# A change to a kernel

A Trainium2 kernel in Tile for eight cores. Each change is traced through the code before it is run; then its result is given, and at the end why.

## The inputs

From the reference program:

~~~python
kernel_name = 'mk_adaln_d1_jaxref_r8_d33931'
~~~

The reference program's inputs, by name, type and shape, before any split over the cores:

~~~text
L0_attn_x: bfloat16 [2, 1024, 256]
L0_attn_weight_qkv: bfloat16 [3072, 256]
L0_attn_weight_proj: bfloat16 [256, 2048]
L0_ffn_SU_ug: bfloat16 [256]
L0_ffn_SU_dp: bfloat16 [1024]
L0_ffn_Wscale_ug: bfloat16 [2048]
L0_ffn_Wscale_dp: bfloat16 [256]
L0_ffn_W_up: bfloat16 [1024, 256]
L0_ffn_W_gate: bfloat16 [1024, 256]
L0_ffn_W_down: bfloat16 [256, 1024]
L0_c: bfloat16 [2, 256]
L0_wmod: bfloat16 [256, 1536]
~~~

## The kernel

This version passes the check below.

~~~python
import contextlib
import numpy as np
import ml_dtypes
import concourse.bass as bass
from concourse import mybir
BF = mybir.dt.bfloat16
F32 = mybir.dt.float32
ALU = mybir.AluOpType
ACTF = mybir.ActivationFunctionType
G8 = [list(range(8))]
XB = 1
SCALE = 1.0 / float(np.sqrt(128.0))
def input_shard_spec():
    all8 = ("core_a", "core_b", "hbm")
    grp = ("core_b", "hbm")
    return {
        "L0_attn_x": ("core_a", None, None),
        "L0_c": ("core_a", None),
        "L0_attn_weight_qkv": (grp, None),
        "L0_attn_weight_proj": (None, grp),
        "L0_ffn_W_up": (all8, None),
        "L0_ffn_W_gate": (all8, None),
        "L0_ffn_W_down": (all8, None),
    }
def _hadamard(n):
    h = np.ones((1, 1), np.float32)
    while h.shape[0] < n:
        h = np.block([[h, h], [h, -h]])
    return h
def _consts():
    had = _hadamard(128)
    k = np.arange(128)
    mask = np.where(k[None, :] >= k[:, None], 3.0e38, 0.0).astype(np.float32)
    sel = np.zeros((128, 4, 128), np.float32)
    for r in range(8):
        for p in range(16):
            for blk in range(4):
                sel[r * 16 + p, blk, (blk * 16 + p) * 2 + r // 4] = 1.0
    return np.concatenate([mask, had, -had, sel.reshape(128, 512)], axis=1).astype(ml_dtypes.bfloat16)
def kernel(tc, ins, outs):
    nc = tc.nc
    out = outs[0]
    iddram = nc.inline_tensor(np.eye(128, dtype=np.float32).astype(ml_dtypes.bfloat16), name="kident")
    cdram = nc.inline_tensor(_consts(), name="kconsts")
    with contextlib.ExitStack() as es:
        cp = es.enter_context(tc.tile_pool(name="const", bufs=1))
        wk = es.enter_context(tc.tile_pool(name="work", bufs=2))
        wo = es.enter_context(tc.tile_pool(name="wo", bufs=3))
        ep = es.enter_context(tc.tile_pool(name="ep", bufs=1))
        pp = es.enter_context(tc.tile_pool(name="pp", bufs=6))
        psS = es.enter_context(tc.psum_pool(name="psS", bufs=2))
        psO = es.enter_context(tc.psum_pool(name="psO", bufs=4))
        psM = es.enter_context(tc.psum_pool(name="psM", bufs=2))
        ms = contextlib.ExitStack()
        ms.enter_context(tc.manual_schedule())
        def mps(name="m", dt=F32, w=512):
            return psM.tile([128, w], dt, name=name, tag="m")
        def sps(name="s", dt=F32, w=512):
            return psS.tile([128, w], dt, name=name, tag="s")
        def ops(name="o", dt=F32, w=258):
            return psO.tile([128, w], dt, name=name, tag="o")
        xt = cp.tile([128, 8, 256], BF, name="xt")
        xr = ins["L0_attn_x"][0].rearrange("(t p) f -> p t f", p=128)
        cc2 = cp.tile([128, 2], BF, name="cc2")
        ident = cp.tile([128, 128], BF, name="ident")
        wm = cp.tile([128, 2, 1536], BF, name="wm")
        wmr = ins["L0_wmod"].rearrange("(t p) f -> p t f", p=128)
        wq = cp.tile([128, 6, 256], BF, name="wq")
        kc = cp.tile([128, 896], BF, name="kc")
        mask = kc[:, 0:128]
        had = kc[:, 128:256]
        nhad = kc[:, 256:384]
        sel = kc[:, 384:896].rearrange("p (b t) -> p b t", b=4)
        rows = cp.tile([14, 128], BF, name="rows")
        wug = cp.tile([128, 2, 256], BF, name="wug")
        wdn = cp.tile([32, 1024], BF, name="wdn")
        wp = cp.tile([128, 2, 512], BF, name="wp")
        nc.sync.dma_start(out=xt[:, 0:2, :], in_=xr[:, 0:2, :])
        nc.sync.dma_start(out=cc2[:], in_=ins["L0_c"][0].rearrange("(t p) -> p t", p=128))
        nc.sync.dma_start(out=xt[:, 2:4, :], in_=xr[:, 2:4, :])
        nc.sync.dma_start(out=ident[:], in_=iddram[:, :])
        nc.sync.dma_start(out=wq[:], in_=ins["L0_attn_weight_qkv"].rearrange("(t p) f -> p t f", p=128))
        nc.sync.dma_start(out=wm[:, :, 0:512], in_=wmr[:, :, 0:512])
        nc.sync.dma_start(out=xt[:, 4:8, :], in_=xr[:, 4:8, :])
        nc.sync.dma_start(out=kc[:], in_=cdram[:, :])
        nc.sync.dma_start(out=wm[:, :, 512:1536], in_=wmr[:, :, 512:1536])
        nc.sync.dma_start(out=rows[0:8, :], in_=ins["L0_ffn_SU_dp"].rearrange("(t f) -> t f", f=128))
        nc.sync.dma_start(out=rows[8:10, :], in_=ins["L0_ffn_SU_ug"].rearrange("(t f) -> t f", f=128))
        nc.sync.dma_start(out=rows[10:12, :], in_=ins["L0_ffn_Wscale_dp"].rearrange("(t f) -> t f", f=128))
        pid = nc.sync.partition_id()
        ws = ins["L0_ffn_Wscale_ug"].rearrange("(u t f) -> u t f", u=2, f=128)
        nc.sync.dma_start(out=rows[12:14, :], in_=ws[:, bass.ds(pid, 1), :].rearrange("u t f -> (u t) f"))
        nc.sync.dma_start(out=wp[:], in_=ins["L0_attn_weight_proj"].rearrange("(t p) f -> p t f", p=128))
        nc.sync.dma_start(out=wug[:, 0, :], in_=ins["L0_ffn_W_up"][:, :])
        nc.sync.dma_start(out=wug[:, 1, :], in_=ins["L0_ffn_W_gate"][:, :])
        nc.sync.dma_start(out=wdn[:], in_=ins["L0_ffn_W_down"][:, :])
        wrm = cp.tile([128, 512], BF, name="wrm")
        nc.vector.memset(wrm[:], 0.0)
        tl = cp.tile([128, 1], F32, name="tl")
        nc.scalar.activation(tl[:], wrm[:, 0:1], ACTF.Tanh)
        vS = cp.tile([128, 8, 130], BF, name="vS")
        nc.vector.memset(vS[:, :, 128:130], 1.0)
        wps = mps("warm")
        def warm(n, w=512):
            for _ in range(n):
                nc.tensor.matmul(wps[:, 0:w], lhsT=wrm[:, 0:128], rhs=wrm[:, 0:w], start=True, stop=True)
        warm(9)
        stats = cp.tile([128, 8, 6], F32, name="stats")
        mv = cp.tile([128, 8, 2], F32, name="mv")
        rstd = cp.tile([128, 8], F32, name="rstd")
        ve = cp.tile([128, 8], F32, name="ve")
        nhalf = cp.tile([128, 8], F32, name="nhalf")
        nc.gpsimd.memset(nhalf[:], -0.5)
        nmr = cp.tile([128, 8], F32, name="nmr")
        xn = cp.tile([128, 8, 256], BF, name="xn")
        hT = cp.tile([128, 2, 1024], BF, name="hT")
        qT = cp.tile([128, 8, 4, 128], BF, name="qT")
        kT = cp.tile([128, 1024], BF, name="kT")
        wqT = cp.tile([128, 2, 768], BF, name="wqT")
        modT = cp.tile([128, 12], F32, name="modT")
        g1a = cp.tile([128, 2], F32, name="g1a")
        def ln_stats(j, n=2):
            for t in range(2 * j, 2 * j + n):
                nc.vector.bn_stats(stats[:, t, :], xt[:, t, :])
            for t in range(2 * j, 2 * j + n):
                nc.vector.bn_aggr(mv[:, t, :], stats[:, t, :])
            s = slice(2 * j, 2 * j + n)
            nc.vector.tensor_scalar(ve[:, s], mv[:, s, 1], 1e-5, None, ALU.add)
            nc.gpsimd.tensor_tensor(rstd[:, s], ve[:, s], nhalf[:, s], ALU.pow)
        def norm_dve(t):
            nc.vector.tensor_scalar(xn[:, t, :], xt[:, t, :], mv[:, t, 0:1], rstd[:, t:t + 1], ALU.subtract, ALU.mult)
        def norm_act(t):
            nc.vector.scalar_tensor_tensor(nmr[:, t:t + 1], mv[:, t, 0:1], -1.0, rstd[:, t:t + 1], ALU.mult, ALU.mult)
            nc.scalar.activation(xn[:, t, :], xt[:, t, :], ACTF.Identity, scale=rstd[:, t:t + 1], bias=nmr[:, t:t + 1])
        def ln_transpose(j):
            p0 = ops("xT", BF, 256)
            p1 = ops("xT", BF, 256)
            for u in range(2):
                for f, ps in ((0, p0), (1, p1)):
                    nc.tensor.transpose(ps[:, u * 128:u * 128 + 128], xn[:, 2 * j + u, f * 128:f * 128 + 128], ident[:])
            nc.scalar.activation(hT[:, 0, j * 256:j * 256 + 256], p0[:], ACTF.Identity, scale=g1a[:, 0:1], bias=modT[:, 0:1])
            nc.vector.tensor_scalar(hT[:, 1, j * 256:j * 256 + 256], p1[:], g1a[:, 1:2], modT[:, 1:2], ALU.mult, ALU.add)
        def k_half(hf):
            tok = slice(hf * 512, hf * 512 + 512)
            ps = ops("k", F32, 512)
            for t in range(2):
                nc.tensor.matmul(ps[:], lhsT=wqT[:, t, 512:640], rhs=hT[:, t, tok], start=(t == 0), stop=(t == 1))
            nc.scalar.copy(kT[:, tok], ps[:])
        def q_half(hf, h):
            tok = slice(hf * 512, hf * 512 + 512)
            ps = ops("q", F32, 512)
            for t in range(2):
                nc.tensor.matmul(ps[:], lhsT=wqT[:, t, h * 128:h * 128 + 128], rhs=hT[:, t, tok], start=(t == 0), stop=(t == 1))
            dst = qT[:, 4 * hf:4 * hf + 4, h, :]
            src = ps[:].rearrange("p (b q) -> p b q", b=4)
            if hf == 0 or h != 3:
                nc.scalar.copy(dst, src)
            else:
                nc.vector.tensor_copy(dst, src)
        def v_half(hf):
            ps = ops("v", F32, 512)
            for m in range(4):
                for t in range(2):
                    nc.tensor.matmul(ps[:, m * 128:m * 128 + 128], lhsT=hT[:, t, hf * 512 + m * 128:hf * 512 + m * 128 + 128], rhs=wqT[:, t, 640:768], start=(t == 0), stop=(t == 1))
            nc.vector.tensor_copy(vS[:, 4 * hf:4 * hf + 4, 0:128], ps[:].rearrange("p (m d) -> p m d", m=4))
        ln_stats(0)
        ch = cp.tile([128, 2], F32, name="ch")
        nc.vector.tensor_scalar(ch[:], cc2[:], 0.5, None, ALU.mult)
        th = cp.tile([128, 2], F32, name="th")
        nc.scalar.activation(th[:], cc2[:], ACTF.Tanh, scale=0.5)
        scT = cp.tile([128, 2], BF, name="scT")
        nc.vector.scalar_tensor_tensor(scT[:], th[:], 1.0, ch[:], ALU.add, ALU.mult)
        ps = mps("mod1")
        ln_stats(1)
        pws = []
        for t in range(2):
            pw = sps("wt", BF, 768)
            for m in range(6):
                nc.tensor.transpose(pw[:, m * 128:m * 128 + 128], wq[:, m, t * 128:t * 128 + 128], ident[:])
            pws.append(pw)
        norm_act(1)
        norm_dve(0)
        nc.scalar.copy(wqT[:, 0, :], pws[0][:])
        for o in range(4):
            for t in range(2):
                nc.tensor.matmul(ps[:, o:o + 1], lhsT=wm[:, t, o * 128:o * 128 + 128], rhs=scT[:, t:t + 1], start=(t == 0), stop=(t == 1))
        norm_dve(2)
        norm_dve(3)
        nc.vector.tensor_scalar(g1a[:], ps[:, 2:4], 1.0, None, ALU.add)
        nc.vector.tensor_copy(modT[:, 0:4], ps[:, 0:4])
        nc.vector.tensor_copy(wqT[:, 1, :], pws[1][:])
        ln_transpose(0)
        warm(1)
        ln_transpose(1)
        warm(1)
        ln_stats(2)
        ln_stats(3)
        for t in range(4, 8):
            norm_dve(t)
        k_half(0)
        q_half(0, 0)
        q_half(0, 1)
        q_half(0, 2)
        q_half(0, 3)
        v_half(0)
        vec = cp.tile([128, 14], F32, name="vec")
        def t_vec():
            ps = mps("vt", BF, 16)
            nc.tensor.transpose(ps[:, 0:14], rows[:], ident[0:14, 0:14])
            nc.vector.tensor_copy(vec[:], ps[:, 0:14])
        def clamp_gate(dst, src, tmp):
            nc.gpsimd.tensor_scalar(tmp, src, 0.0, 2.0, ALU.is_ge, ALU.mult)
            nc.gpsimd.tensor_scalar(tmp, tmp, -1.0, None, ALU.add)
            nc.gpsimd.tensor_tensor(dst, src, tmp, ALU.mult)
            nc.gpsimd.tensor_scalar(dst, dst, 0.25, None, ALU.max)
            nc.gpsimd.tensor_tensor(dst, dst, tmp, ALU.mult)
        def diag(dst, col):
            nc.gpsimd.tensor_tensor(dst, ident[:], col.broadcast_to([128, 128]), ALU.mult)
        gate = cp.tile([128, 12], F32, name="gate")
        gtmp = cp.tile([128, 12], F32, name="gtmp")
        dga = cp.tile([128, 2, 128], BF, name="dga")
        pay = cp.tile([128, 784], BF, name="pay")
        nc.vector.memset(pay[:, 780:784], 0.0)
        def t_mod():
            ps = mps("mod2")
            for o in range(4, 12):
                for t in range(2):
                    nc.tensor.matmul(ps[:, o:o + 1], lhsT=wm[:, t, o * 128:o * 128 + 128], rhs=scT[:, t:t + 1], start=(t == 0), stop=(t == 1))
            nc.vector.tensor_copy(modT[:, 4:12], ps[:, 4:12])
            clamp_gate(gate[:, 4:12], modT[:, 4:12], gtmp[:, 4:12])
            for t in range(2):
                diag(dga[:, t, :], gate[:, 4 + t:5 + t])
        def t_payx():
            gw = wk.tile([128, 6], F32, name="gw")
            nc.gpsimd.tensor_scalar(gw[:, 0:2], modT[:, 8:10], 1.0, None, ALU.add)
            nc.gpsimd.tensor_copy(gw[:, 2:4], modT[:, 6:8])
            nc.gpsimd.tensor_tensor(gw[:, 4:6], gate[:, 10:12], vec[:, 10:12], ALU.mult)
            nc.gpsimd.tensor_copy(pay[:, 768:774], gw[:])
            nc.gpsimd.tensor_tensor(pay[:, 774:780], gw[:], pay[:, 768:774], ALU.subtract)
        wpT = cp.tile([128, 4, 256], BF, name="wpT")
        def t_wp(pr):
            ps = mps("wpt")
            for h in range(2):
                for t in range(2):
                    nc.tensor.matmul(ps[:, h * 256 + t * 128:h * 256 + t * 128 + 128], lhsT=wp[:, t, (2 * pr + h) * 128:(2 * pr + h) * 128 + 128], rhs=dga[:, t, :], start=True, stop=True)
            nc.scalar.copy(wpT[:, 2 * pr:2 * pr + 2, :], ps[:].rearrange("p (h f) -> p h f", h=2))
        dg = cp.tile([128, 2, 128], BF, name="dg")
        wt1 = cp.tile([128, 2, 256], BF, name="wt1")
        wd1 = cp.tile([128, 256], BF, name="wd1")
        bt = [cp.tile([128, 8, 32], F32, name="bt%d" % s) for s in range(4)]
        wall = cp.tile([128, 8, 784], BF, name="wall")
        def t_dg():
            for u in range(2):
                diag(dg[:, u, :], vec[:, 12 + u:13 + u])
        def t_wt1():
            ps = mps("wt1p")
            for t in range(2):
                for u in range(2):
                    nc.tensor.matmul(ps[:, t * 256 + u * 128:t * 256 + u * 128 + 128], lhsT=wug[:, u, t * 128:t * 128 + 128], rhs=dg[:, u, :], start=True, stop=True)
            nc.scalar.copy(wt1[:], ps[:].rearrange("p (t f) -> p t f", t=2))
        def t_wdt():
            ps = mps("wdt", BF, 256)
            for b in range(8):
                nc.tensor.transpose(ps[:, b * 32:b * 32 + 32], wdn[:, b * 128:b * 128 + 128], ident[0:32, 0:32])
            nc.vector.tensor_copy(wd1[:], ps[:])
        def t_wh():
            ps = mps("wh")
            for a in range(2):
                for t in range(2):
                    nc.tensor.matmul(ps[:, a * 256:a * 256 + 256], lhsT=(nhad if a == 1 and t == 1 else had), rhs=wt1[:, t, :], start=(t == 0), stop=(t == 1))
            for a in range(2):
                nc.vector.tensor_scalar(pay[:, a * 256:a * 256 + 256], ps[:, a * 256:a * 256 + 256], vec[:, 8 + a:9 + a], 1.0 / 16.0, ALU.mult, ALU.mult)
        def t_wdh():
            ps = mps("wdh", F32, 256)
            nc.tensor.matmul(ps[:], lhsT=had, rhs=wd1[:], start=True, stop=True)
            nc.vector.tensor_scalar(bt[0][:].rearrange("p b o -> p (b o)"), ps[:], 1.0 / 32.0, None, ALU.mult)
            for s in range(3):
                src = bt[s][:].rearrange("p (a c d) o -> p c a (d o)", c=2, d=1 << s)
                dst = bt[s + 1][:].rearrange("p (a c d) o -> p c a (d o)", c=2, d=1 << s)
                nc.gpsimd.tensor_tensor(dst[:, 0], src[:, 0], src[:, 1], ALU.add)
                nc.gpsimd.tensor_tensor(dst[:, 1], src[:, 0], src[:, 1], ALU.subtract)
            nc.gpsimd.tensor_tensor(pay[:, 512:768].rearrange("p (b o) -> p b o", b=8), bt[3][:], vec[:, 0:8].unsqueeze(2).broadcast_to([128, 8, 32]), ALU.mult)
        def exch(dst, src, **pat):
            with tc.collective(replica_groups=G8, shared_outs=[dst], sems=1) as cc:
                (recv,) = cc.sems
                inc = cc.remote_dma_broadcast_einops(dst, src, remote_sem=recv, **pat)
                cc.wait_inc(recv, inc, acquire=[dst])
        def send_part(cc, sem, c):
            return cc.remote_dma_broadcast_einops(rec[c][:], part[c][:].rearrange("p b f -> p (b f)"), remote_sem=sem, rearrange="R (p S) f -> S (R p) f")
        def exch_part(c):
            with tc.collective(replica_groups=G8, shared_outs=[rec[c][:]], sems=1) as cc:
                (recv,) = cc.sems
                inc = send_part(cc, recv, c)
                cc.wait_inc(recv, inc, acquire=[rec[c][:]])
        def t_wgather():
            exch(wall[:], pay[:], repeat="R p f -> S p R f")
        GB = cp.tile([128, 256], F32, name="GB")
        gcol = cp.tile([128, 4, 64, 2], BF, name="gcol")
        mx = cp.tile([128, 2, 4], F32, name="mx")
        def t_gcol():
            nc.vector.tensor_tensor(mx[:], wall[:, 0:8:4, 768:772], wall[:, 0:8:4, 774:778], ALU.add)
            for b in range(2):
                for hl in range(2):
                    nc.gpsimd.tensor_copy(gcol[:, 2 * hl:2 * hl + 2, :, b], wall[:, 4 * b, 772 + 6 * hl:774 + 6 * hl].unsqueeze(2).broadcast_to([128, 2, 64]))
        def t_GB():
            ps = ops("gb", F32, 256)
            for t in range(2):
                for hl in range(2):
                    nc.tensor.matmul(ps[:, t * 128:t * 128 + 128], lhsT=gcol[:, 2 * hl + t].rearrange("p q b -> p (q b)"), rhs=ident[:], start=(hl == 0), stop=(hl == 1))
            nc.scalar.copy(GB[:], ps[:])
        rl = cp.tile([128, 8, 4], F32, name="rl")
        SPLIT = [(0, 4), (4, XB), (4 + XB, 3 - XB), (7, 1)]
        part = [cp.tile([128, w, 256], BF, name="part%d" % c) for c, (_, w) in enumerate(SPLIT)]
        rec = [cp.tile([128, w * 256], BF, name="rec%d" % c) for c, (_, w) in enumerate(SPLIT)]
        home = {b0 + j: (c, j) for c, (b0, w) in enumerate(SPLIT) for j in range(w)}
        def pdst(i):
            c, j = home[i]
            return part[c][:, j, :]
        def rsrc(i):
            c, j = home[i]
            return rec[c][:, j * 256:j * 256 + 256]
        order = [3, 0, 1, 4, 2, 5, 6, 7]
        units = []
        for i in order:
            ks = list(range(i))
            ks.insert((i + 1) // 2, i)
            for n, k in enumerate(ks):
                units.append((i, k, n == 0, n == len(ks) - 1))
        P = {}
        O = {}
        def emit_qk(u):
            i, k, first, last = units[u]
            s = sps()
            nc.tensor.matmul(s[:], lhsT=kT[:, k * 128:k * 128 + 128], rhs=qT[:, i].rearrange("p h q -> p (h q)"), start=True, stop=True)
            p = pp.tile([128, 4, 128], BF, name="p", tag="p")
            if u == len(units) - 1:
                for j in range(2):
                    nc.scalar.activation(p[:, 2 * j:2 * j + 2].rearrange("p h q -> p (h q)"), s[:, j * 256:j * 256 + 256], ACTF.Exp, scale=SCALE)
            else:
                nc.scalar.activation(p[:].rearrange("p h q -> p (h q)"), s[:], ACTF.Exp, scale=SCALE)
            if k == i:
                nc.vector.tensor_tensor(p[:], p[:], mask.unsqueeze(1).broadcast_to([128, 4, 128]), ALU.min)
            P[u] = p
        def emit_pv(u):
            i, k, first, last = units[u]
            if first:
                O[i] = [ops(), ops()]
            p = P.pop(u)
            for h in range(4):
                o = O[i][h // 2]
                nc.tensor.matmul(o[:, (h % 2) * 129:(h % 2) * 129 + 129], lhsT=p[:, h, :], rhs=vS[:, k, 0:129], start=(first and h % 2 == 0), stop=(last and h % 2 == 1), skip_group_check=True)
            if last:
                on = wo.tile([128, 4, 128], BF, name="on", tag="on")
                def rec_l(j):
                    ov = O[i][j][:].rearrange("p (h d) -> p h d", h=2)
                    nc.vector.reciprocal(rl[:, i, 2 * j:2 * j + 2], ov[:, :, 128])
                late = u == len(units) - 1
                rec_l(0)
                if not late:
                    rec_l(1)
                for j in range(2):
                    if late and j == 1:
                        rec_l(1)
                    ov = O[i][j][:].rearrange("p (h d) -> p h d", h=2)
                    nc.vector.tensor_tensor(on[:, 2 * j:2 * j + 2, :], ov[:, :, 0:128], rl[:, i, 2 * j:2 * j + 2].unsqueeze(2).broadcast_to([128, 2, 128]), ALU.mult)
                return on
        def emit_tr(i, on):
            pt = mps("oT", BF)
            for h in range(4):
                nc.tensor.transpose(pt[:, h * 128:h * 128 + 128], on[:, h, :], ident[:])
            ot = wk.tile([128, 4, 128], BF, name="ot", tag="ot")
            nc.vector.tensor_copy(ot[:].rearrange("p h q -> p (h q)"), pt[:])
            return ot
        def proj_mm(i, ot):
            pj = mps("pj", F32, 256)
            for h in range(4):
                nc.tensor.matmul(pj[:], lhsT=ot[:, h, :], rhs=wpT[:, h, :], start=(h == 0), stop=(h == 3))
            return pj
        def proj_out(i, pj):
            nc.vector.scalar_tensor_tensor(pdst(i), xt[:, i, :], 0.25, pj[:], ALU.mult, ALU.add)
        def emit_proj(i, ot):
            proj_out(i, proj_mm(i, ot))
        def finish_last(i, on, between):
            ots = []
            for j in range(2):
                pt = (mps if j == 0 else ops)("oT", BF, 256)
                for h in range(2):
                    nc.tensor.transpose(pt[:, h * 128:h * 128 + 128], on[:, 2 * j + h, :], ident[:])
                ot = wk.tile([128, 2, 128], BF, name="otl", tag="otl")
                nc.vector.tensor_copy(ot[:].rearrange("p h q -> p (h q)"), pt[:])
                ots.append(ot)
                if j == 0:
                    between()
            pj = ops("pj", F32, 256)
            for h in range(4):
                nc.tensor.matmul(pj[:], lhsT=ots[h // 2][:, h % 2, :], rhs=wpT[:, h, :], start=(h == 0), stop=(h == 3))
            nc.vector.scalar_tensor_tensor(pdst(i), xt[:, i, :], 0.25, pj[:], ALU.mult, ALU.add)
        okc = cp.tile([128, 2, 32], F32, name="okc")
        okb = cp.tile([128, 1], BF, name="okb")
        onec = cp.tile([128, 128], BF, name="onec")
        nc.gpsimd.memset(onec[:], 1.0)
        badf = cp.tile([128, 1], BF, name="badf")
        def check_sums():
            rlv = rl[:].rearrange("p b h -> p (b h)")
            nc.gpsimd.tensor_scalar(okc[:, 0], rlv, 1e-20, None, ALU.is_ge)
            nc.gpsimd.tensor_scalar(okc[:, 1], rlv, 1e20, None, ALU.is_le)
            nc.gpsimd.tensor_tensor(okc[:, 0], okc[:, 0], okc[:, 1], ALU.mult)
            for w in (16, 8, 4, 2):
                nc.gpsimd.tensor_tensor(okc[:, 0, 0:w], okc[:, 0, 0:w], okc[:, 0, w:2 * w], ALU.add)
            nc.gpsimd.tensor_tensor(okb[:], okc[:, 0, 0:1], okc[:, 0, 1:2], ALU.add)
        def count_bad():
            pc = ops("cnt", F32, 2)
            nc.tensor.matmul(pc[:, 0:1], lhsT=onec[:], rhs=okb[:], start=True, stop=True)
            nc.vector.tensor_scalar(badf[:], pc[:, 0:1], 4095.5, None, ALU.is_lt)
        def put_flag(yo):
            nc.gpsimd.tensor_copy(yo[:, 256:258], badf[:].broadcast_to([128, 2]))
        class Tok:
            def __init__(self, tag, blocks):
                self.tag, self.blocks = tag, blocks
                self.m = 32 * len(blocks)
            def t(self, name, shape, dt):
                return wk.tile(shape, dt, name=name + self.tag, tag=name + self.tag)
            def sel(self, px):
                self.sel_mm(px)
                self.stats()
                self.rstd()
            def sel_mm(self, px):
                m = self.m
                for j, blk in enumerate(self.blocks):
                    nc.tensor.matmul(px, lhsT=sel[:, j, 0:m], rhs=rsrc(blk), start=(j == 0), stop=(j == len(self.blocks) - 1))
                self.px = px
            def stats(self):
                self.st = self.t("st", [self.m, 6], F32)
                nc.vector.bn_stats(self.st[:], self.px)
            def rstd(self):
                m = self.m
                m2 = self.t("m2", [m, 4], F32)
                nc.vector.bn_aggr(m2[:, 0:2], self.st[:])
                nc.vector.tensor_scalar(m2[:, 3:4], m2[:, 1:2], 1e-5, None, ALU.add)
                nc.gpsimd.tensor_tensor(m2[:, 2:3], m2[:, 3:4], nhalf[0:m, 0:1], ALU.pow)
                self.m2 = m2
            def norm(self):
                self.xc = self.t("xc", [self.m, 256], BF)
                nc.vector.tensor_scalar(self.xc[:], self.px, self.m2[:, 0:1], None, ALU.subtract)
            def scale_diag(self):
                self.rd = self.t("rd", [self.m, self.m], BF)
                nc.vector.tensor_scalar(self.rd[:], ident[0:self.m, 0:self.m], self.m2[:, 2:3], None, ALU.mult)
            def copy_x1(self):
                self.x1 = self.t("x1", [self.m, 256], F32)
                nc.scalar.copy(self.x1[:], self.px)
            def tr_mm(self, pts):
                for t in range(2):
                    nc.tensor.matmul(pts[t], lhsT=self.xc[:, t * 128:t * 128 + 128], rhs=self.rd[:], start=True, stop=True)
            def down(self, lhs, n):
                if n == 0:
                    self.py = ops("py", F32, 256)
                    self.yo = self.t("yo", [self.m, 258], BF)
                for k in (2 * n, 2 * n + 1):
                    nc.tensor.matmul(self.py[0:self.m, :].rearrange("p (r o) -> p r o", r=8), lhsT=lhs(k), rhs=wall[:, :, 512 + k * 32:544 + k * 32], start=(k == 0), stop=(k == 7))
            def fin(self, between=None):
                y1 = self.t("y1", [self.m, 256], F32)
                nc.vector.tensor_tensor(y1[:], self.py[0:self.m, :], GB[0:self.m, :], ALU.mult)
                if between is not None:
                    between()
                nc.vector.tensor_tensor(self.yo[:, 0:256], y1[:], self.x1[:], ALU.add)
            def gather(self, flag=False, split=1):
                yo, n = self.yo, self.m // split
                w = 258 if flag else 256
                ev = ep.tile([128, 8, w], BF, name="ev" + self.tag, tag="ev" + self.tag)
                H = [slice(q, q + n) for q in range(0, self.m, n)]
                with tc.collective(replica_groups=G8, shared_outs=[ev[:]], sems=split) as cc:
                    incs = [cc.remote_dma_broadcast_einops(ev[h, :, :], yo[h, 0:w], remote_sem=sem, repeat="R p f -> S p R f") for h, sem in zip(H, cc.sems)]
                    for h, sem, inc in zip(H, cc.sems, incs):
                        cc.wait_inc(sem, inc, acquire=[ev[h, :, :]])
                for h in H:
                    t0 = self.blocks[0] * 128 + h.start * 4
                    if flag:
                        for b in range(2):
                            dst = out[b, t0:t0 + n * 4, :].rearrange("(q r) f -> q r f", r=8)
                            nc.sync.dma_start(out=dst, in_=ev[h.start + b:h.stop:2, :, 0:256])
                    else:
                        dst = out[:, t0:t0 + n * 4, :].rearrange("b (q r) f -> q b (r f)", r=8)
                        nc.sync.dma_start(out=dst, in_=ev[h, :, :].rearrange("p r f -> p (r f)"))
                return ev
        class Ffn:
            def __init__(self, tag, N):
                self.tag, self.N = tag, N
                self.h2 = wk.tile([128, 2, N], BF, name="h2" + tag, tag="h2" + tag)
                self.gT = wk.tile([128, 8, N], BF, name="gT" + tag, tag="gT" + tag)
            def tr_out(self, pts, spread):
                for t in range(2):
                    for b in range(2):
                        wx = mx[:, b, :]
                        src = pts[t].rearrange("p (q b) -> p b q", b=2)[:, b, :]
                        dst = self.h2[:, t, :].rearrange("p (q b) -> p b q", b=2)[:, b, :]
                        if t == 0 or not spread:
                            nc.scalar.activation(dst, src, ACTF.Identity, scale=wx[:, t:t + 1], bias=wx[:, 2 + t:3 + t])
                        else:
                            nc.vector.tensor_scalar(dst, src, wx[:, t:t + 1], wx[:, 2 + t:3 + t], ALU.mult, ALU.add)
            def _ug(self, dst, n, off):
                N = self.N
                for r in range(2):
                    for t in range(2):
                        nc.tensor.matmul(dst[:, r * N:r * N + N], lhsT=wall[:, 2 * n + r, t * 256 + off:t * 256 + off + 128], rhs=self.h2[:, t, :], start=(t == 0), stop=(t == 1))
            def gate(self, n):
                pg = sps("pg", F32, 2 * self.N)
                self._ug(pg, n, 128)
                self.sg = wo.tile([128, 2 * self.N], F32, name="sg" + self.tag, tag="sg" + self.tag)
                nc.scalar.activation(self.sg[:], pg[:], ACTF.Silu)
            def up(self, n):
                pu = ops("pu", F32, 2 * self.N)
                self._ug(pu, n, 0)
                nc.vector.tensor_tensor(self.gT[:, 2 * n:2 * n + 2, :].rearrange("p r q -> p (r q)"), self.sg[:], pu[:], ALU.mult)
            def cols(self, c0, n):
                return lambda k: self.gT[:, k, c0:c0 + n]
        NX = 32 * XB
        NA, NB = 128 + NX, 128 - NX
        def toks():
            return Tok("A", [0, 1, 2, 3]), Tok("X", list(range(4, 4 + XB))), Tok("B", list(range(4 + XB, 8)))
        TA, TX, TB = toks()
        fa, fb = Ffn("a", NA), Ffn("b", NB)
        sh = {}
        def pair_views():
            pt = ops("x2T", F32, 2 * NA)
            return [pt[:, t * NA:t * NA + NA] for t in range(2)]
        def one_views():
            return [p("x2T", F32, NB)[:] for p in (mps, ops)]
        def selA(T, X):
            sh["px"] = ops("x1", F32, 512)
            T.sel(sh["px"][:, 0:256])
        def selX(X):
            X.sel(sh["px"][0:X.m, 256:512])
        def pair_tr(T, X):
            sh["pt"] = pair_views()
            T.tr_mm([p[:, 0:128] for p in sh["pt"]])
            X.tr_mm([p[:, 128:NA] for p in sh["pt"]])
        nu = len(units)
        todo = {u: [] for u in range(nu + 12)}
        def at(u, f):
            todo[u].append(f)
        at(0, lambda: k_half(1))
        at(0, lambda: q_half(1, 0))
        at(1, t_vec)
        at(1, t_mod)
        at(1, t_dg)
        at(1, lambda: q_half(1, 1))
        at(2, lambda: q_half(1, 2))
        at(3, lambda: q_half(1, 3))
        at(3, lambda: v_half(1))
        at(8, t_wdt)
        at(5, lambda: t_wp(0))
        at(6, lambda: t_wp(1))
        at(10, t_wdh)
        at(11, t_wt1)
        at(11, t_payx)
        at(13, t_wh)
        at(15, t_wgather)
        at(28, lambda: selA(TA, TX))
        at(29, t_gcol)
        at(29, TA.norm)
        at(30, lambda: selX(TX))
        at(31, TA.scale_diag)
        at(31, TX.norm)
        at(32, t_GB)
        at(32, TX.scale_diag)
        at(34, lambda: pair_tr(TA, TX))
        emit_qk(0)
        ln_transpose(2)
        ln_transpose(3)
        emit_qk(1)
        for u in range(nu):
            if u + 2 < nu:
                emit_qk(u + 2)
            on = emit_pv(u)
            if on is not None:
                i = units[u][0]
                cell = {}
                def f_tr(i=i, on=on, cell=cell):
                    cell["ot"] = emit_tr(i, on)
                def f_pj(i=i, cell=cell):
                    emit_proj(i, cell["ot"])
                if u < nu - 1:
                    at(u + 3, f_tr)
                    if i != 6:
                        at(u + 6, f_pj)
                    else:
                        cell6 = cell
                    if i == 2:
                        at(u + 6, lambda: exch_part(0))
                    if i == (2 if XB == 1 else 5):
                        at(u + 6, lambda: exch_part(1))
                else:
                    last = (lambda f: finish_last(i, on, f),)
            for f in todo[u]:
                f()
        for u in range(nu, nu + 12):
            for f in todo[u]:
                f()
        fa.tr_out(sh["pt"], spread=False)
        nc.scalar.activation(tl[:], wrm[:, 0:1], ACTF.Silu)
        pj6 = proj_mm(6, cell6["ot"])
        last[0](lambda: proj_out(6, pj6))
        with tc.collective(replica_groups=G8, shared_outs=[rec[2][:], rec[3][:]], sems=2) as cc:
            incs = [send_part(cc, cc.sems[j], 2 + j) for j in range(2)]
            check_sums()
            for j in range(2):
                cc.wait_inc(cc.sems[j], incs[j], acquire=[rec[2 + j][:]])
        for n in range(2):
            fa.gate(n)
            fa.up(n)
        TA.copy_x1()
        fa.gate(2)
        pxb = ops("x1", F32, 256)
        TB.sel_mm(pxb[0:NB, :])
        TB.stats()
        fa.up(2)
        TB.rstd()
        fa.gate(3)
        fa.up(3)
        TX.copy_x1()
        count_bad()
        for n in range(4):
            TA.down(fa.cols(0, 128), n)
        TB.norm()
        put_flag(TA.yo)
        TA.fin(between=TB.scale_diag)
        kt = mps("keep", F32, 256)
        def keep(n):
            for _ in range(n):
                nc.tensor.matmul(kt[:], lhsT=wrm[:, 0:128], rhs=wrm[:, 0:256], start=True, stop=True)
        for n in range(3):
            TX.down(fa.cols(128, NX), n)
        ptb = one_views()
        TB.tr_mm(ptb)
        fb.tr_out(ptb, spread=True)
        TX.down(fa.cols(128, NX), 3)
        TB.copy_x1()
        TX.fin()
        keep(3)
        ev = TA.gather(flag=True)
        flag = cp.tile([1, 8], mybir.dt.int32, name="flag")
        fsum = cp.tile([1, 8], F32, name="fsum")
        TX.gather()
        nc.gpsimd.tensor_copy(fsum[:], ev[0:1, :, 256])
        for w in (4, 2, 1):
            nc.gpsimd.tensor_tensor(fsum[:, 0:w], fsum[:, 0:w], fsum[:, w:2 * w], ALU.add)
        nc.gpsimd.tensor_copy(flag[:], fsum[:])
        for n in range(4):
            fb.gate(n)
            fb.up(n)
        for n in range(4):
            TB.down(fb.cols(0, NB), n)
        TB.fin()
        TB.gather(split=4)
        ms.close()
        sl = es.enter_context(tc.tile_pool(name="slow", bufs=2))
        rv = nc.values_load(flag[0:1, 0:1], min_val=0, max_val=8)
        with tc.If(rv > 0, preferred_fallthrough_block=False):
            mk = sl.tile([128, 128], F32, name="mk", tag="mk")
            pm = mps("mk", BF, 128)
            nc.tensor.transpose(pm[:], mask, ident[:])
            nc.vector.tensor_scalar(mk[:], pm[:], 1.5e38, 2.0, ALU.subtract, ALU.mult)
            for i in range(8):
                n = i + 1
                on = wo.tile([128, 4, 128], BF, name="on", tag="on")
                for h in range(4):
                    sc = sl.tile([128, 1024], F32, name="sc", tag="sc")
                    for k0 in range(0, n, 4):
                        w = min(4, n - k0) * 128
                        ps = sps("ss")
                        nc.tensor.matmul(ps[:, 0:w], lhsT=qT[:, i, h, :], rhs=kT[:, k0 * 128:k0 * 128 + w], start=True, stop=True)
                        nc.scalar.copy(sc[:, k0 * 128:k0 * 128 + w], ps[:, 0:w])
                    nc.vector.tensor_tensor(sc[:, i * 128:n * 128], sc[:, i * 128:n * 128], mk[:], ALU.min)
                    rm = sl.tile([128, 2], F32, name="rm", tag="rm")
                    nc.vector.reduce_max(rm[:, 0:1], sc[:, 0:n * 128], axis=mybir.AxisListType.X)
                    nc.vector.tensor_scalar(rm[:, 1:2], rm[:, 0:1], -SCALE, None, ALU.mult)
                    pe = sl.tile([128, 1024], BF, name="pe", tag="pe")
                    nc.scalar.activation(pe[:, 0:n * 128], sc[:, 0:n * 128], ACTF.Exp, scale=SCALE, bias=rm[:, 1:2])
                    pt = sps("pt", BF, 1024)
                    for k in range(n):
                        nc.tensor.transpose(pt[:, k * 128:k * 128 + 128], pe[:, k * 128:k * 128 + 128], ident[:])
                    pq = sl.tile([128, 1024], BF, name="pq", tag="pq")
                    nc.vector.tensor_copy(pq[:, 0:n * 128], pt[:, 0:n * 128])
                    o = ops("os", F32, 129)
                    for k in range(n):
                        nc.tensor.matmul(o[:], lhsT=pq[:, k * 128:k * 128 + 128], rhs=vS[:, k, 0:129], start=(k == 0), stop=(k == n - 1))
                    rs = sl.tile([128, 1], F32, name="rs", tag="rs")
                    nc.vector.reciprocal(rs[:], o[:, 128:129])
                    nc.vector.tensor_scalar(on[:, h, :], o[:, 0:128], rs[:], None, ALU.mult)
                emit_proj(i, emit_tr(i, on))
            for c in range(4):
                exch_part(c)
            SA, SX, SB = toks()
            selA(SA, SX)
            selX(SX)
            for T in (SA, SX):
                T.norm()
                T.scale_diag()
                T.copy_x1()
            pair_tr(SA, SX)
            pxs = ops("x1", F32, 256)
            SB.sel(pxs[0:NB, :])
            SB.norm()
            SB.scale_diag()
            SB.copy_x1()
            pts = one_views()
            SB.tr_mm(pts)
            ga, gb = Ffn("a", NA), Ffn("b", NB)
            ga.tr_out(sh["pt"], spread=False)
            gb.tr_out(pts, spread=False)
            for f in (ga, gb):
                for n in range(4):
                    f.gate(n)
                    f.up(n)
            for T, lhs in ((SA, ga.cols(0, 128)), (SX, ga.cols(128, NX)), (SB, gb.cols(0, NB))):
                for n in range(4):
                    T.down(lhs, n)
                T.fin()
                T.gather()
~~~

## The check

Each version is built for the chip and then run in the instruction-level simulator with its race detector on. The run must end, and the outputs must be finite and agree with the reference within bounds. A version can fail by a data race, a semaphore race, a deadlock, NaN or inf, wrong values, a read of memory that it has not written, or a refusal by the build. The simulator fills memory that was never written with NaN and refuses most reads of bytes that still belong to an earlier tile. Tile gives a tile its slot at its first write; tiles of one tag take their slots in the order in which the code first writes them, while other ready work may be reordered; a deadlock over slots is found when the kernel is built.

## Change 1, to the kernel above

~~~diff
--- before.py
+++ after.py
@@ -303,7 +303,7 @@
                 for hl in range(2):
                     nc.gpsimd.tensor_copy(gcol[:, 2 * hl:2 * hl + 2, :, b], wall[:, 4 * b, 772 + 6 * hl:774 + 6 * hl].unsqueeze(2).broadcast_to([128, 2, 64]))
         def t_GB():
-            ps = ops("gb", F32, 256)
+            ps = mps("gb", F32, 256)
             for t in range(2):
                 for hl in range(2):
                     nc.tensor.matmul(ps[:, t * 128:t * 128 + 128], lhsT=gcol[:, 2 * hl + t].rearrange("p q b -> p (q b)"), rhs=ident[:], start=(hl == 0), stop=(hl == 1))
@@ -463,25 +463,31 @@
                 if between is not None:
                     between()
                 nc.vector.tensor_tensor(self.yo[:, 0:256], y1[:], self.x1[:], ALU.add)
-            def gather(self, flag=False, split=1):
-                yo, n = self.yo, self.m // split
-                w = 258 if flag else 256
-                ev = ep.tile([128, 8, w], BF, name="ev" + self.tag, tag="ev" + self.tag)
-                H = [slice(q, q + n) for q in range(0, self.m, n)]
-                with tc.collective(replica_groups=G8, shared_outs=[ev[:]], sems=split) as cc:
-                    incs = [cc.remote_dma_broadcast_einops(ev[h, :, :], yo[h, 0:w], remote_sem=sem, repeat="R p f -> S p R f") for h, sem in zip(H, cc.sems)]
-                    for h, sem, inc in zip(H, cc.sems, incs):
-                        cc.wait_inc(sem, inc, acquire=[ev[h, :, :]])
-                for h in H:
-                    t0 = self.blocks[0] * 128 + h.start * 4
-                    if flag:
+            def recv_tile(self, w=256):
+                self.w = w
+                self.ev = ep.tile([self.m, 8, w], BF, name="ev" + self.tag, tag="ev" + self.tag)
+                return self.ev[:]
+            def send(self, cc, sems):
+                n = self.m // len(sems)
+                self.got = []
+                for j, sem in enumerate(sems):
+                    h = slice(j * n, j * n + n)
+                    inc = cc.remote_dma_broadcast_einops(self.ev[h, :, :], self.yo[h, 0:self.w], remote_sem=sem, repeat="R p f -> S p R f")
+                    self.got.append((h, sem, inc))
+            def take(self, cc):
+                for h, sem, inc in self.got:
+                    cc.wait_inc(sem, inc, acquire=[self.ev[h, :, :]])
+            def store(self, engs):
+                for j, (h, _, _) in enumerate(self.got):
+                    eng = engs[j % len(engs)]
+                    t0, n = self.blocks[0] * 128 + h.start * 4, h.stop - h.start
+                    if self.w != 256:
                         for b in range(2):
                             dst = out[b, t0:t0 + n * 4, :].rearrange("(q r) f -> q r f", r=8)
-                            nc.sync.dma_start(out=dst, in_=ev[h.start + b:h.stop:2, :, 0:256])
+                            eng.dma_start(out=dst, in_=self.ev[h.start + b:h.stop:2, :, 0:256])
                     else:
                         dst = out[:, t0:t0 + n * 4, :].rearrange("b (q r) f -> q b (r f)", r=8)
-                        nc.sync.dma_start(out=dst, in_=ev[h, :, :].rearrange("p r f -> p (r f)"))
-                return ev
+                        eng.dma_start(out=dst, in_=self.ev[h, :, :].rearrange("p r f -> p (r f)"))
         class Ffn:
             def __init__(self, tag, N):
                 self.tag, self.N = tag, N
@@ -521,15 +527,14 @@
         fa, fb = Ffn("a", NA), Ffn("b", NB)
         sh = {}
         def pair_views():
-            pt = ops("x2T", F32, 2 * NA)
+            pt = sps("x2T", F32, 2 * NA)
             return [pt[:, t * NA:t * NA + NA] for t in range(2)]
         def one_views():
             return [p("x2T", F32, NB)[:] for p in (mps, ops)]
         def selA(T, X):
-            sh["px"] = ops("x1", F32, 512)
-            T.sel(sh["px"][:, 0:256])
+            T.sel(ops("x1", F32, 256)[:])
         def selX(X):
-            X.sel(sh["px"][0:X.m, 256:512])
+            X.sel(ops("x1", F32, 256)[0:X.m, :])
         def pair_tr(T, X):
             sh["pt"] = pair_views()
             T.tr_mm([p[:, 0:128] for p in sh["pt"]])
@@ -555,15 +560,15 @@
         at(11, t_payx)
         at(13, t_wh)
         at(15, t_wgather)
-        at(28, lambda: selA(TA, TX))
-        at(29, t_gcol)
-        at(29, TA.norm)
+        at(28, t_gcol)
+        at(29, lambda: selA(TA, TX))
         at(30, lambda: selX(TX))
+        at(30, TA.norm)
         at(31, TA.scale_diag)
         at(31, TX.norm)
         at(32, t_GB)
-        at(32, TX.scale_diag)
-        at(34, lambda: pair_tr(TA, TX))
+        at(33, TX.scale_diag)
+        at(35, lambda: pair_tr(TA, TX))
         emit_qk(0)
         ln_transpose(2)
         ln_transpose(3)
@@ -609,49 +614,53 @@
             fa.gate(n)
             fa.up(n)
         TA.copy_x1()
+        TX.copy_x1()
         fa.gate(2)
         pxb = ops("x1", F32, 256)
         TB.sel_mm(pxb[0:NB, :])
         TB.stats()
+        TB.rstd()
         fa.up(2)
-        TB.rstd()
         fa.gate(3)
         fa.up(3)
-        TX.copy_x1()
         count_bad()
         for n in range(4):
             TA.down(fa.cols(0, 128), n)
         TB.norm()
-        put_flag(TA.yo)
-        TA.fin(between=TB.scale_diag)
+        TB.scale_diag()
         kt = mps("keep", F32, 256)
         def keep(n):
             for _ in range(n):
                 nc.tensor.matmul(kt[:], lhsT=wrm[:, 0:128], rhs=wrm[:, 0:256], start=True, stop=True)
-        for n in range(3):
-            TX.down(fa.cols(128, NX), n)
         ptb = one_views()
         TB.tr_mm(ptb)
-        fb.tr_out(ptb, spread=True)
-        TX.down(fa.cols(128, NX), 3)
-        TB.copy_x1()
-        TX.fin()
-        keep(3)
-        ev = TA.gather(flag=True)
+        for n in range(4):
+            TX.down(fa.cols(128, NX), n)
+        put_flag(TX.yo)
         flag = cp.tile([1, 8], mybir.dt.int32, name="flag")
-        fsum = cp.tile([1, 8], F32, name="fsum")
-        TX.gather()
-        nc.gpsimd.tensor_copy(fsum[:], ev[0:1, :, 256])
-        for w in (4, 2, 1):
-            nc.gpsimd.tensor_tensor(fsum[:, 0:w], fsum[:, 0:w], fsum[:, w:2 * w], ALU.add)
-        nc.gpsimd.tensor_copy(flag[:], fsum[:])
-        for n in range(4):
-            fb.gate(n)
-            fb.up(n)
-        for n in range(4):
-            TB.down(fb.cols(0, NB), n)
-        TB.fin()
-        TB.gather(split=4)
+        fsum = cp.tile([1, 2], F32, name="fsum")
+        fjunk = cp.tile([1, 8], F32, name="fjunk")
+        nc.gpsimd.memset(fsum[:], 0.0)
+        with tc.collective(replica_groups=G8, shared_outs=[TA.recv_tile(), TX.recv_tile(258), TB.recv_tile()], sems=7) as cc:
+            TA.fin(between=lambda: fb.tr_out(ptb, spread=True))
+            TA.send(cc, cc.sems[0:2])
+            TB.copy_x1()
+            TX.fin()
+            TX.send(cc, cc.sems[2:3])
+            for n in range(4):
+                fb.gate(n)
+                fb.up(n)
+            for n in range(4):
+                TB.down(fb.cols(0, NB), n)
+            TB.fin()
+            TB.send(cc, cc.sems[3:7])
+            for T in (TA, TX, TB):
+                T.take(cc)
+        nc.scalar.activation(fjunk[:], TX.ev[0:1, :, 256], ACTF.Copy, accum_out=fsum[:, 0:1])
+        nc.scalar.copy(flag[:], fsum[:, 0:1].broadcast_to([1, 8]))
+        TA.store([nc.sync])
+        TX.store([nc.sync])
+        TB.store([nc.sync, nc.scalar])
         ms.close()
         sl = es.enter_context(tc.tile_pool(name="slow", bufs=2))
         rv = nc.values_load(flag[0:1, 0:1], min_val=0, max_val=8)
@@ -715,5 +724,8 @@
             for T, lhs in ((SA, ga.cols(0, 128)), (SX, ga.cols(128, NX)), (SB, gb.cols(0, NB))):
                 for n in range(4):
                     T.down(lhs, n)
-                T.fin()
-                T.gather()
+                with tc.collective(replica_groups=G8, shared_outs=[T.recv_tile()], sems=1) as cc:
+                    T.fin()
+                    T.send(cc, cc.sems)
+                    T.take(cc)
+                T.store([nc.sync])
~~~

### Trace

1. The diff, hunk by hunk.
- `t_GB`: the `ps` tile moves from tag "o" (psO, 4 banks) to tag "m" (psM, 2 banks).
- `Tok.gather` becomes `recv_tile`, `send`, `take` and `store`. The receive tile is `[self.m, 8, w]` where it was `[128, 8, w]`.
- `pair_views` moves from "o" to "s". `selA` and `selX` each take their own "o" tile of 256 fp32.
- Schedule entries 28 to 35 shift: `t_gcol` to 28, `selA` to 29, `TA.norm` to 30, `TX.scale_diag` to 33, `pair_tr` to 35.
- Tail: `TX.copy_x1` comes earlier, `put_flag(TA.yo)` becomes `put_flag(TX.yo)`, `keep(3)` goes, one collective with 7 semaphores replaces three, the flag sum moves to a ScalarE accumulator, and stores come after it.
- Slow path: `T.gather()` becomes an explicit collective with one semaphore per token.

2. Tag "o". Units per block in `order` are 4, 1, 2, 5, 3, 6, 7, 8, so `nu` = 36 and block 7 covers units 28 to 35. `emit_pv(28)` takes two "o" banks, `selA` at 29 the third, `selX` at 30 the fourth. Does something need a fifth before a release? `t_GB` at 32 would have, but it now takes "m". In `finish_last` the `ops("oT")` and `ops("pj")` tiles follow the last reads of `O[7][0]` and `O[7][1]`, the `tensor_tensor` lines of `emit_pv`. So they reuse those banks.

3. Then `fa.up(0)` and `fa.up(1)` take "o" banks while both x1 tiles are still held, because `TA.copy_x1()` and `TX.copy_x1()` come after. Slots come from a free pool, so the banks of `oT` and `pj` serve. The old code held `px` across the same two calls with another tile rotating past it, which agrees with a free pool. After the copies, the live set peaks at `pxb`, `TA.py`, `ptb[1]` and `TX.py`: four. `TA.fin`, `fb.tr_out`, `TB.copy_x1` and `TX.fin` then free all four before `fb.up` wants them. No cycle.

4. Tags "s" and "m". `pair_tr` at 35 writes 320 fp32 per partition, 1280 bytes, into one bank. The last score tiles are read by the exponentials, issued at or before u = 33, and no later `emit_qk` exists. `fa.tr_out` reads the tile before `fa.gate` asks for more "s" slots. For "m", `gb` is read by `nc.scalar.copy(GB[:], ps[:])` before `pj6` and the first `oT`; two banks suffice. `kt` is now never written, so it takes no slot.

5. Order of the moved statistics. `t_gcol` at 28 writes `mx` and `gcol` from `wall`, whose collective was issued at 15. `selA` at 29 reads `rec[0]`, and `exch_part(0)` was entered in `todo` at unit 14 + 6 = 20; `exch_part(1)` likewise, ahead of `selX` at 30. `TX.scale_diag` at 33 writes `TX.rd`, which `pair_tr` at 35 reads. Each producer precedes its reader.

6. The flag's new home. The line is `put_flag(TX.yo)`, and `put_flag` lies between two hunks whose headers show no line shift, so it is unchanged: `nc.gpsimd.tensor_copy(yo[:, 256:258], badf[:].broadcast_to([128, 2]))`. What shape is the destination? `TX` is `Tok("X", list(range(4, 4 + XB)))` with `XB = 1`, so its block list is [4] and `self.m = 32 * len(blocks)` = 32. `down` makes `self.yo = self.t("yo", [self.m, 258], BF)`, that is [32, 258]. So `yo[:, 256:258]` is [32, 2], 64 elements.

7. The source is `badf`, a [128, 1] tile, broadcast to [128, 2], 256 elements over 128 partitions. Before the change the argument was `TA.yo`, with m = 128, and both sides were [128, 2]. Could any line trim the source to 32 rows? `put_flag` has a literal 128 and no slice by `yo`'s height; the call passes only the tile. The two operands disagree in partition count. The Trainium skill's SBUF page says an instruction carries a single active channel count for its operands, so one copy cannot read 128 partitions and write 32. The copy is an elementwise one with unequal operand shapes, and it is reached whenever the kernel is traced, not at run time on a branch.

8. The rest of the flag path. `fsum` is cleared by GpSimd and filled by the accumulator of a Copy over eight values of `TX.ev[0:1, :, 256]`; `flag` gets the value cast to int32. Had the copy been shaped well, each of eight values is 0 or 1 and the sum stays within `max_val=8`.

9. The collective. `TA.send` uses `sems[0:2]` with 64 rows each, `TX.send` one semaphore with 32, `TB.send` four with 24 each: 2 + 1 + 4 = 7, matching `sems=7`. Each semaphore has one broadcast and one `wait_inc` with its own `inc`, so no wait can be met by another's increment. `TX.send` sends `yo[h, 0:258]`, needing columns 256 and 257, which only step 6's copy writes. The receive tiles of 128, 32 and 96 rows cover all slices.

10. Stores. In `TX.store`, `self.w` is 258, so slices `b:32:2` give 16 partitions against `out[b, 512:640, :]` as (16, 8, 256); shapes agree. For TB, slice j starts at token 640 + 96j, ending at 1024. In the slow path `recv_tile()` gives w = 256 again, with `T.yo[h, 0:256]` sent, so the flag columns are not needed there.

11. Weighing. Slot use, semaphores and store indices close. The mismatch in steps 6 and 7 does not: a [32, 2] destination is given a [128, 2] source on every trace of the kernel, ahead of any simulated instruction. The forecast is that the builder stops at `put_flag(TX.yo)` over the operand shapes. The small remaining doubt is whether the builder compares them, which no printed line shows.

Verdict before the run: the build refuses it (chance of passing: 4 in 100).

### Result

The version was refused by the build.

~~~text
AssertionError: tensor_copy partition size mismatch: AP[0] has 32 partitions, AP[1] has 128 partitions
~~~

## Trying a fix

Steps 6 and 7 already found this fault. In the message AP[0] is `yo[:, 256:258]` of `TX.yo`, with 32 partitions, and AP[1] is `badf[:].broadcast_to([128, 2])`, with 128. The repair trims the source to `NX` rows; the flag stays on TX.

~~~diff
--- before.py
+++ after.py
@@ -414,5 +414,5 @@
             nc.vector.tensor_scalar(badf[:], pc[:, 0:1], 4095.5, None, ALU.is_lt)
         def put_flag(yo):
-            nc.gpsimd.tensor_copy(yo[:, 256:258], badf[:].broadcast_to([128, 2]))
+            nc.gpsimd.tensor_copy(yo[:, 256:258], badf[0:NX, :].broadcast_to([NX, 2]))
         class Tok:
             def __init__(self, tag, blocks):
~~~

`NX` is 32, equal to the height of `TX.yo`, and is set before `put_flag(TX.yo)` runs. The all-ones `onec` gives every row of `badf` the same count, so the first 32 rows lose nothing. The patch adds no tile or semaphore. The remaining risk is a second fault that the build stop hid: the seven-semaphore collective with compute inside it, the ScalarE accumulator that fills `fsum`, or the slot order of tag "o". Passing is more likely than not. Chance of passing: 77 in 100.

The patched version passed the check.

The run confirms that the trimmed copy builds and that the rest of change 1 passes with it; the patched version was not run on a chip. The patch cures the fault and gives nothing up. One phrase of the forecast is false: "gives every row of `badf` the same count". The shared count is in `pc`; `badf` holds the result of its comparison with 4095.5.

## Why change 1 failed

The deciding rule is that both operands of a `tensor_copy` span equally many partitions. It comes from the message, and the Trainium skill's SBUF page agrees: an instruction carries a single active channel count. Before the change the helper received `TA.yo`, whose four blocks give the height that `put_flag` has as a literal.

On a chip. The build refuses this version, so no program exists and nothing reaches a chip.

The trace in hindsight. The forecast was right, and by the real cause. Steps 6 and 7 decided it, and both hold.

Step 3 argued its free pool from the old code; the patched version keeps the same tiles, builds and passes, so no deadlock over slots was hidden behind the refusal. Step 11 doubted that the builder compares the shapes; the message settles that. The refusal alone left the slot and semaphore steps untested. The patched version's pass agrees with their conclusions, without testing each one alone.

To carry over. When a change passes a smaller tile to a helper that hard-codes a partition count, compute that tile's height from its constructor and compare it with the other operand of each copy or elementwise instruction in the helper.
